# Pacing of the indirect row scatters into the expert slots in the mixture phase

A Trainium2 kernel in raw Bass, reviewed for correctness before it was run.

## The reference

~~~python
import numpy as np
import jax
import jax.numpy as jnp
def _softmax(x, axis=-1):
    return jax.nn.softmax(x, axis=axis)
def _gelu(x):
    return jax.nn.gelu(x, approximate=True)
def _silu(x):
    return jax.nn.silu(x)
def _sigmoid(x):
    return jax.nn.sigmoid(x)
def _layernorm(x, axis=-1, eps=1e-05):
    m = jnp.mean(x, axis=axis, keepdims=True)
    v = jnp.var(x, axis=axis, keepdims=True)
    return (x - m) / jnp.sqrt(v + eps)
def _scatter_add(tgt, idx, src, axis=0):
    return tgt.at[idx].add(src)
def _segment_sum(src, seg, n):
    return jax.ops.segment_sum(src, seg, n)
kernel_name = 'mk_flamingo_gated_d2_seqx_r4_f5c8e8'
def setup_inputs(seed: int=0):
    np.random.seed(seed)
    _w = jnp.asarray
    def _rec_inputs():
        import jax
        import jax.numpy as jnp
        _rk = jax.random.key(seed)
        x = -0.0002928 + 1 * jax.random.normal(jax.random.fold_in(_rk, 1), (4, 512, 256), jnp.float32)
        _lenS = 512 - jax.random.randint(jax.random.fold_in(_rk, 7), (4,), 0, max(1, 512 // 4) + 1, jnp.int32)
        _lenS2 = 512 - jax.random.randint(jax.random.fold_in(_rk, 8), (4,), 0, max(1, 512 // 4) + 1, jnp.int32)
        _ctx_1024P = jax.random.normal(jax.random.fold_in(_rk, 11), (4, 16, 256), jnp.float32)
        _ctx_1024c = jax.random.dirichlet(jax.random.fold_in(_rk, 511), 0.3 * jnp.ones((16,), jnp.float32), (4, 512))
        _ctx_1024t = jnp.einsum('bsk,bkd->bsd', _ctx_1024c, _ctx_1024P)
        _ctx_1024t = _ctx_1024t * jax.lax.rsqrt(jnp.mean(jnp.square(_ctx_1024t)) + 1e-12) * 0.953939
        ctx_1024 = -1.39393e-06 + 0.999914 * (_ctx_1024t + 0.3 * jax.random.normal(jax.random.fold_in(_rk, 611), (4, 512, 256), jnp.float32))
        _validS = jnp.arange(512)[None, :] < _lenS[:, None]
        _validS2 = jnp.arange(512)[None, :] < _lenS2[:, None]
        _causal = jnp.tril(jnp.ones((512, 512), dtype=bool))
        mask_BxS2_bk1 = jnp.broadcast_to(_validS2[:, :], (4, 512))
        mask_SxS2_fk1 = jnp.where(jnp.broadcast_to(_validS2[0:1, :], (512, 512)), 1.0, 0.0).astype(jnp.float32)
        _g = jax.random.normal(jax.random.fold_in(_rk, 9001), (2, 2), jnp.float32)
        _g = jnp.sign(_g) * jnp.maximum(jnp.abs(_g), 1.0) + (_g == 0) * 1.0
        g_xattn = _g[0]
        g_ffn = _g[1]
        return (x, ctx_1024, mask_BxS2_bk1, mask_SxS2_fk1, g_xattn, g_ffn)
    x, ctx_1024, mask_BxS2_bk1, mask_SxS2_fk1, g_xattn, g_ffn = _rec_inputs()
    def _L0_xattn_setup():
        import jax, jax.numpy as jnp
        import numpy as np
        B, S, D, H = (2, 512, 256, 16)
        DH = D // H
        key = jax.random.key(seed)
        ks = jax.random.split(key, 16)
        inp = {'query': jax.random.normal(ks[0], (B, S, D), jnp.float32), 'key': jax.random.normal(ks[1], (B, S, D), jnp.float32), 'value': jax.random.normal(ks[2], (B, S, D), jnp.float32), 'key_padding_mask': jnp.arange(S)[None, :] < jnp.array([S, S - 64])[:, None], 'relative_bias': jax.random.normal(ks[3], (1, H, S, S), jnp.float32) * 0.1}
        sc = 1.0 / np.sqrt(D)
        for i, n in enumerate(['q', 'k', 'v', 'o']):
            inp[f'W{n}'] = jax.random.normal(ks[4 + 2 * i], (D, D), jnp.float32) * sc
            inp[f'b{n}'] = jnp.zeros((D,), jnp.float32)
        return inp
    _L0_xattn_all = _L0_xattn_setup()
    _L0_xattn_in = {k: v for k, v in _L0_xattn_all.items() if k in ('relative_bias', 'Wq', 'bq', 'Wk', 'bk', 'Wv', 'bv', 'Wo', 'bo')}
    del _L0_xattn_all
    def _L0_ffn_setup():
        import jax, jax.numpy as jnp
        import numpy as np
        B, S, H = (8, 1024, 256)
        NAV = 128
        E = 8
        F = 2 * H
        key = jax.random.key(seed)
        ks = jax.random.split(key, 12)
        def w(k, shape, fan_in):
            return jax.random.normal(k, shape, dtype=jnp.float32) / np.sqrt(fan_in)
        return {'hidden_states': jax.random.normal(ks[0], (B, S, H), dtype=jnp.float32), 'Wp1': w(ks[1], (H, NAV), H), 'bp1': jnp.zeros((NAV,), jnp.float32), 'Wp2': w(ks[2], (NAV, E), NAV), 'bp2': jnp.zeros((E,), jnp.float32), 'W1': w(ks[3], (E, H, F), H), 'b1': jnp.zeros((E, F), jnp.float32), 'W2': w(ks[4], (E, F, H), F), 'b2': jnp.zeros((E, H), jnp.float32), 'Wo': w(ks[5], (H, H), H), 'bo': jnp.zeros((H,), jnp.float32)}
    _L0_ffn_all = _L0_ffn_setup()
    _L0_ffn_in = {k: v for k, v in _L0_ffn_all.items() if k in ('Wp1', 'bp1', 'Wp2', 'bp2', 'W1', 'b1', 'W2', 'b2', 'Wo', 'bo')}
    del _L0_ffn_all
    def _L1_xattn_setup():
        import jax, jax.numpy as jnp
        import numpy as np
        B, S, D, H = (2, 512, 256, 16)
        DEPTH = D // H
        def _split_heads(x):
            b, s, _ = x.shape
            return x.reshape(b, s, H, DEPTH).transpose(0, 2, 1, 3)
        key = jax.random.key(seed)
        ks = jax.random.split(key, 12)
        inp = {'xq': jax.random.normal(ks[0], (B, S, D), jnp.float32), 'xk': jax.random.normal(ks[1], (B, S, D), jnp.float32), 'xv': jax.random.normal(ks[2], (B, S, D), jnp.float32), 'mask': jnp.triu(jnp.ones((S, S), jnp.float32), k=1)}
        scale = 1.0 / np.sqrt(D)
        inp['Wq'] = jax.random.normal(ks[3], (D, D), jnp.float32) * scale
        inp['bq'] = jnp.zeros((D,), jnp.float32)
        inp['Wk'] = jax.random.normal(ks[4], (D, D), jnp.float32) * scale
        inp['bk'] = jnp.zeros((D,), jnp.float32)
        inp['Wv'] = jax.random.normal(ks[5], (D, D), jnp.float32) * scale
        inp['bv'] = jnp.zeros((D,), jnp.float32)
        inp['Wo'] = jax.random.normal(ks[6], (D, D), jnp.float32) * scale
        inp['bo'] = jnp.zeros((D,), jnp.float32)
        return inp
    _L1_xattn_all = _L1_xattn_setup()
    _L1_xattn_in = {k: v for k, v in _L1_xattn_all.items() if k in ('Wq', 'bq', 'Wk', 'bk', 'Wv', 'bv', 'Wo', 'bo')}
    del _L1_xattn_all
    def _L1_ffn_setup():
        import jax, jax.numpy as jnp
        import numpy as np
        HIDDEN_SIZE = 256
        NUM_EXPERTS = 8
        MOE_INTERMEDIATE_SIZE = 352
        NUM_EXPERTS_PER_TOK = 2
        SHARED_EXPERT_INTERMEDIATE_SIZE = 704
        B, T = (2, 256)
        W_SCALE = 0.02
        key = jax.random.key(seed)
        ks = jax.random.split(key, 8)
        H, E, I, SI = (HIDDEN_SIZE, NUM_EXPERTS, MOE_INTERMEDIATE_SIZE, SHARED_EXPERT_INTERMEDIATE_SIZE)
        return {'x': jax.random.normal(ks[0], (B, T, H), jnp.float32), 'gate_w': jax.random.normal(ks[1], (E, H), jnp.float32) * W_SCALE, 'experts_gate_up': jax.random.normal(ks[2], (E, 2 * I, H), jnp.float32) * W_SCALE, 'experts_down': jax.random.normal(ks[3], (E, H, I), jnp.float32) * W_SCALE, 'shared_gate_w': jax.random.normal(ks[4], (SI, H), jnp.float32) * W_SCALE, 'shared_up_w': jax.random.normal(ks[5], (SI, H), jnp.float32) * W_SCALE, 'shared_down_w': jax.random.normal(ks[6], (H, SI), jnp.float32) * W_SCALE, 'shared_expert_gate_w': jax.random.normal(ks[7], (1, H), jnp.float32) * W_SCALE}
    _L1_ffn_all = _L1_ffn_setup()
    _L1_ffn_in = {k: v for k, v in _L1_ffn_all.items() if k in ('gate_w', 'experts_gate_up', 'experts_down', 'shared_gate_w', 'shared_up_w', 'shared_down_w', 'shared_expert_gate_w')}
    del _L1_ffn_all
    return {'x': x, 'ctx_1024': ctx_1024, 'mask_BxS2_bk1': mask_BxS2_bk1, 'mask_SxS2_fk1': mask_SxS2_fk1, 'g_xattn': g_xattn, 'g_ffn': g_ffn, 'L0_xattn_relative_bias': _L0_xattn_in['relative_bias'], 'L0_xattn_Wq': _L0_xattn_in['Wq'], 'L0_xattn_bq': _L0_xattn_in['bq'], 'L0_xattn_Wk': _L0_xattn_in['Wk'], 'L0_xattn_bk': _L0_xattn_in['bk'], 'L0_xattn_Wv': _L0_xattn_in['Wv'], 'L0_xattn_bv': _L0_xattn_in['bv'], 'L0_xattn_Wo': _L0_xattn_in['Wo'], 'L0_xattn_bo': _L0_xattn_in['bo'], 'L0_ffn_Wp1': _L0_ffn_in['Wp1'], 'L0_ffn_bp1': _L0_ffn_in['bp1'], 'L0_ffn_Wp2': _L0_ffn_in['Wp2'], 'L0_ffn_bp2': _L0_ffn_in['bp2'], 'L0_ffn_W1': _L0_ffn_in['W1'], 'L0_ffn_b1': _L0_ffn_in['b1'], 'L0_ffn_W2': _L0_ffn_in['W2'], 'L0_ffn_b2': _L0_ffn_in['b2'], 'L0_ffn_Wo': _L0_ffn_in['Wo'], 'L0_ffn_bo': _L0_ffn_in['bo'], 'L1_xattn_Wq': _L1_xattn_in['Wq'], 'L1_xattn_bq': _L1_xattn_in['bq'], 'L1_xattn_Wk': _L1_xattn_in['Wk'], 'L1_xattn_bk': _L1_xattn_in['bk'], 'L1_xattn_Wv': _L1_xattn_in['Wv'], 'L1_xattn_bv': _L1_xattn_in['bv'], 'L1_xattn_Wo': _L1_xattn_in['Wo'], 'L1_xattn_bo': _L1_xattn_in['bo'], 'L1_ffn_gate_w': _L1_ffn_in['gate_w'], 'L1_ffn_experts_gate_up': _L1_ffn_in['experts_gate_up'], 'L1_ffn_experts_down': _L1_ffn_in['experts_down'], 'L1_ffn_shared_gate_w': _L1_ffn_in['shared_gate_w'], 'L1_ffn_shared_up_w': _L1_ffn_in['shared_up_w'], 'L1_ffn_shared_down_w': _L1_ffn_in['shared_down_w'], 'L1_ffn_shared_expert_gate_w': _L1_ffn_in['shared_expert_gate_w']}
def reference(x, ctx_1024, mask_BxS2_bk1, mask_SxS2_fk1, g_xattn, g_ffn, L0_xattn_relative_bias, L0_xattn_Wq, L0_xattn_bq, L0_xattn_Wk, L0_xattn_bk, L0_xattn_Wv, L0_xattn_bv, L0_xattn_Wo, L0_xattn_bo, L0_ffn_Wp1, L0_ffn_bp1, L0_ffn_Wp2, L0_ffn_bp2, L0_ffn_W1, L0_ffn_b1, L0_ffn_W2, L0_ffn_b2, L0_ffn_Wo, L0_ffn_bo, L1_xattn_Wq, L1_xattn_bq, L1_xattn_Wk, L1_xattn_bk, L1_xattn_Wv, L1_xattn_bv, L1_xattn_Wo, L1_xattn_bo, L1_ffn_gate_w, L1_ffn_experts_gate_up, L1_ffn_experts_down, L1_ffn_shared_gate_w, L1_ffn_shared_up_w, L1_ffn_shared_down_w, L1_ffn_shared_expert_gate_w):
    import jax
    import jax.numpy as jnp
    def _L0_xattn_ref(query, key, value, key_padding_mask, relative_bias, Wq, bq, Wk, bk, Wv, bv, Wo, bo):
        import jax, jax.numpy as jnp
        import numpy as np
        B, S, D, H = (2, 512, 256, 16)
        DH = D // H
        def split_heads(x):
            b, s, _ = x.shape
            return x.reshape(b, s, H, DH).transpose(0, 2, 1, 3)
        q = split_heads(query @ Wq.T + bq)
        k = split_heads(key @ Wk.T + bk)
        v = split_heads(value @ Wv.T + bv)
        scores = jnp.einsum('bhqd,bhkd->bhqk', q, k) / jnp.sqrt(jnp.asarray(DH, q.dtype))
        scores = scores + relative_bias
        scores = jnp.where(key_padding_mask[:, None, None, :], scores, -jnp.inf)
        attn = jax.nn.softmax(scores, axis=-1)
        out = jnp.einsum('bhqk,bhkd->bhqd', attn, v)
        out = out.transpose(0, 2, 1, 3).reshape(query.shape[0], query.shape[1], D)
        return out @ Wo.T + bo
    def _L0_ffn_ref(hidden_states, Wp1, bp1, Wp2, bp2, W1, b1, W2, b2, Wo, bo):
        import jax, jax.numpy as jnp
        import numpy as np
        B, S, H = (8, 1024, 256)
        NAV = 128
        E = 8
        F = 2 * H
        last = hidden_states[:, -1, :]
        logits = jax.nn.gelu(last @ Wp1 + bp1, approximate=False) @ Wp2 + bp2
        action_probs = jax.nn.softmax(logits, axis=-1)
        sel = jnp.argmax(action_probs, axis=-1)
        w1 = W1[sel]
        w2 = W2[sel]
        h = jax.nn.gelu(jnp.einsum('bsh,bhf->bsf', hidden_states, w1) + b1[sel][:, None, :], approximate=False)
        reasoned = jnp.einsum('bsf,bfh->bsh', h, w2) + b2[sel][:, None, :]
        out = reasoned @ Wo + bo
        return hidden_states + 0.3 * out
    def _L1_xattn_ref(xq, xk, xv, mask, Wq, bq, Wk, bk, Wv, bv, Wo, bo):
        import jax, jax.numpy as jnp
        import numpy as np
        B, S, D, H = (2, 512, 256, 16)
        DEPTH = D // H
        def _split_heads(x):
            b, s, _ = x.shape
            return x.reshape(b, s, H, DEPTH).transpose(0, 2, 1, 3)
        q = _split_heads(xq @ Wq + bq)
        k = _split_heads(xk @ Wk + bk)
        v = _split_heads(xv @ Wv + bv)
        logits = jnp.einsum('bhqd,bhkd->bhqk', q, k) / jnp.sqrt(jnp.float32(DEPTH))
        logits = logits + mask[None, None, :, :] * -1000000000.0
        weights = jax.nn.softmax(logits, axis=-1)
        attn = jnp.einsum('bhqk,bhkd->bhqd', weights, v)
        concat = attn.transpose(0, 2, 1, 3).reshape(xq.shape[0], -1, D)
        return concat @ Wo + bo
    def _L1_ffn_ref(x, gate_w, experts_gate_up, experts_down, shared_gate_w, shared_up_w, shared_down_w, shared_expert_gate_w):
        import jax, jax.numpy as jnp
        import numpy as np
        HIDDEN_SIZE = 256
        NUM_EXPERTS = 8
        MOE_INTERMEDIATE_SIZE = 352
        NUM_EXPERTS_PER_TOK = 2
        SHARED_EXPERT_INTERMEDIATE_SIZE = 704
        B, T = (2, 256)
        W_SCALE = 0.02
        Bx, Tx, H = x.shape
        E = gate_w.shape[0]
        I = experts_down.shape[2]
        x_flat = x.reshape(Bx * Tx, H)
        logits = x_flat @ gate_w.T
        scores = jax.nn.softmax(logits, axis=-1)
        _, topk_ids = jax.lax.top_k(scores, NUM_EXPERTS_PER_TOK)
        in_topk = jax.nn.one_hot(topk_ids, E, dtype=x.dtype).sum(axis=1)
        w = scores * in_topk
        gu = jnp.einsum('nh,eih->nei', x_flat, experts_gate_up)
        g, u = (gu[..., :I], gu[..., I:])
        h = jax.nn.silu(g) * u
        expert_out = jnp.einsum('nei,ehi->neh', h, experts_down)
        out = jnp.einsum('neh,ne->nh', expert_out, w)
        shared = jax.nn.silu(x_flat @ shared_gate_w.T) * (x_flat @ shared_up_w.T) @ shared_down_w.T
        shared_weight = jax.nn.sigmoid(x_flat @ shared_expert_gate_w.T)
        out = out + shared_weight * shared
        return out.reshape(Bx, Tx, H)
    x = x + jnp.tanh(g_xattn[0]) * _L0_xattn_ref(_layernorm(x, axis=-1), ctx_1024, ctx_1024, mask_BxS2_bk1, L0_xattn_relative_bias, L0_xattn_Wq, L0_xattn_bq, L0_xattn_Wk, L0_xattn_bk, L0_xattn_Wv, L0_xattn_bv, L0_xattn_Wo, L0_xattn_bo)
    x = x + jnp.tanh(g_ffn[0]) * _L0_ffn_ref(_layernorm(x, axis=-1), L0_ffn_Wp1, L0_ffn_bp1, L0_ffn_Wp2, L0_ffn_bp2, L0_ffn_W1, L0_ffn_b1, L0_ffn_W2, L0_ffn_b2, L0_ffn_Wo, L0_ffn_bo)
    x = x + jnp.tanh(g_xattn[1]) * _L1_xattn_ref(_layernorm(x, axis=-1), ctx_1024, ctx_1024, mask_SxS2_fk1, L1_xattn_Wq, L1_xattn_bq, L1_xattn_Wk, L1_xattn_bk, L1_xattn_Wv, L1_xattn_bv, L1_xattn_Wo, L1_xattn_bo)
    x = x + jnp.tanh(g_ffn[1]) * _L1_ffn_ref(_layernorm(x, axis=-1), L1_ffn_gate_w, L1_ffn_experts_gate_up, L1_ffn_experts_down, L1_ffn_shared_gate_w, L1_ffn_shared_up_w, L1_ffn_shared_down_w, L1_ffn_shared_expert_gate_w)
    return x
_drawn_inputs = setup_inputs
def setup_inputs(seed=0):
    import zlib
    import numpy as np
    out = dict(_drawn_inputs(seed))
    spreads = {'g_ffn': (-1.0, 0.6),
     'L0_xattn_bq': (0.0, 0.744),
     'L0_xattn_bk': (0.0, 0.8),
     'L0_xattn_bv': (0.0, 0.1),
     'L0_xattn_bo': (0.0, 0.1),
     'L0_ffn_bp1': (0.0, 0.1),
     'L0_ffn_bp2': (0.0, 0.1),
     'L0_ffn_b1': (0.0, 0.28),
     'L0_ffn_b2': (0.0, 0.1),
     'L0_ffn_bo': (0.0, 0.1),
     'L1_xattn_bq': (0.0, 0.1),
     'L1_xattn_bk': (0.0, 0.8),
     'L1_xattn_bv': (0.0, 0.1),
     'L1_xattn_bo': (0.0, 0.1)}
    factors = {'L0_xattn_relative_bias': 8.0,
     'L1_ffn_gate_w': 8.0,
     'L1_ffn_experts_gate_up': 8.0,
     'L1_ffn_experts_down': 8.0,
     'L1_ffn_shared_gate_w': 3.242,
     'L1_ffn_shared_up_w': 3.384,
     'L1_ffn_shared_down_w': 3.268,
     'L1_ffn_shared_expert_gate_w': 8.0}
    for name, (base, spread) in spreads.items():
        noise = np.random.default_rng([zlib.crc32(name.encode()), seed]).standard_normal(out[name].shape)
        drawn = base * np.exp(spread * noise) if base else spread * noise
        out[name] = jnp.asarray(drawn.astype(out[name].dtype))
    for name, factor in factors.items():
        out[name] = (out[name] * factor).astype(out[name].dtype)
    return out
~~~

## The kernel before

This version passed the check below.

Parts that the change does not touch are left out, as marked.

~~~python
from contextlib import ExitStack
import concourse.bass as bass
from concourse import mybir
ALU = mybir.AluOpType
ACT = mybir.ActivationFunctionType
F32 = mybir.dt.float32
BF16 = mybir.dt.bfloat16
U32 = mybir.dt.uint32
U8 = mybir.dt.uint8
I32 = mybir.dt.int32
P = 128
HP = P // 2
B, S, D = 4, 512, 256
H, DH = 16, 16
N = B * S
DC = D // P
TT = N // P
QT = S // P
E0, F0, NAV = 8, 512, 128
E1, I1, SI = 8, 352, 704
HG = 4
VW = 32
SCALE = 1.0 / DH ** 0.5
DW = D + 4
EPS = 1e-5
NEG = -1.0e30
MASK_C = -1000000000.0
RUNS = [(0, 3), (3, 2), (5, 1)]
KS = DH * 6
PARTS = 8
STORED = 48 * (4 * B // PARTS)
EARLY = 1
SLOT_TILES = -(-(2 * TT + E1 - 1) // 4) * 4
USED_TILES = 2 * TT + E1 - 1
LAST_STEP = USED_TILES - (SLOT_TILES - 4)
def chunks(n):
    return [(a, min(P, n - a)) for a in range(0, n, P)]
def load_context(eng, w, a, layer, ld):
    L = f"L{layer}_xattn_"
# ... lines 40 to 44 left out
def load_rest(eng, sb, w, at, a, layer, ld):
    L = f"L{layer}_xattn_"
# ... lines 47 to 81 left out
def projection_phase(nc, sem, sb, w, at, a, dram, layer, ld, tag):
# ... lines 83 to 92 left out
    NK = DC * B
    NT = 2 * NK
    NV = TT // 2
# ... lines 96 to 308 left out
def attention_phase(nc, sem, sb, at, dram, bias_dram, zeroed, tag):
    per_head_bias = bias_dram is not None
    K = KS + 1 if per_head_bias else KS
    LOADS = 2 * len(RUNS) + (1 if per_head_bias else 0)
# ... lines 313 to 327 left out
    GROUPS = H // HG
    M = HG * B
# ... lines 330 to 723 left out
def routed_ffn_phase(nc, sem, sb, f, args, prefetch, tag):
# ... lines 725 to 727 left out
    FC = F0 // P
    with nc.Block() as block:
        @block.tensor
        def _(pe):
            def up(b, mo):
                n = b * FC + mo
                if mo == 0:
                    pe.wait_ge(f.loaded[b % 2], 64 * (b // 2 + 1))
                if n >= 4:
                    pe.wait_ge(gelu_done, n - 3)
                for c in range(DC):
                    last = nc.tensor.matmul(sb.ps[:, n % 4, :], f.w1[:, b % 2, c, mo * P:(mo + 1) * P],
                                            sb.xT[:, c, b * S:(b + 1) * S], start=(c == 0), stop=(c == DC - 1))
                last.then_inc(up_done, 1)
            def down(b):
                pe.wait_ge(gelu_done, FC * (b + 1))
                for mo in range(DC):
                    if b >= 1:
                        pe.wait_ge(down_kept, DC * (b - 1) + mo + 1)
                    for c in range(FC):
                        last = nc.tensor.matmul(sb.ps[:, 4 + mo, :], f.w2[:, b % 2, c, mo * P:(mo + 1) * P],
                                                f.h[:, b % 2, c, :], start=(c == 0), stop=(c == FC - 1))
                    last.then_inc(down_done, 1)
            def project(b):
                pe.wait_ge(down_kept, DC * (b + 1))
                for v in range(2):
                    if b >= 1:
                        pe.wait_ge(added, 2 * (b - 1) + v + 1)
                    for i in range(2):
                        t = 2 * v + i
                        for c in range(DC):
                            last = nc.tensor.matmul(sb.ps[:, 6 + v, i * D:(i + 1) * D],
                                                    f.rT[:, c, t * P:(t + 1) * P], f.wo[:, c, :],
                                                    start=(c == 0), stop=(c == DC - 1))
                    last.then_inc(out_done, 1)
            for mo in range(FC):
                up(0, mo)
            for b in range(B):
                if b < B - 1:
                    up(b + 1, 0)
                down(b)
                if b < B - 1:
                    up(b + 1, 1)
                project(b)
                for mo in range(2, FC) if b < B - 1 else ():
                    up(b + 1, mo)
        @block.scalar
        def _(act):
            for b in range(B):
                act.wait_ge(f.loaded[b % 2], 64 * (b // 2 + 1))
                for mo in range(FC):
                    n = b * FC + mo
                    act.wait_ge(up_done, n + 1)
                    if b >= 2 and mo == 0:
                        act.wait_ge(down_done, DC * (b - 1))
                    nc.scalar.activation(f.h[:, b % 2, mo, :], sb.ps[:, n % 4, :], ACT.Gelu,
                                         bias=f.b1[:, b % 2, mo:mo + 1]).then_inc(gelu_done, 1)
        @block.vector
        def _(dve):
            for b in range(B):
                for mo in range(DC):
                    dve.wait_ge(down_done, DC * b + mo + 1)
                    if b >= 1 and mo == 0:
                        dve.wait_ge(out_done, 2 * b)
                    nc.vector.tensor_scalar(f.rT[:, mo, :], sb.ps[:, 4 + mo, :], f.b2[:, b % 2, mo:mo + 1], None,
                                            ALU.add).then_inc(down_kept, 1)
                for v in range(2):
                    t = QT * b + 2 * v
                    dve.wait_ge(out_done, 2 * b + v + 1)
                    dve.wait_ge(hid_added, 2 * (2 * b + v + 1))
                    xs = sb.x[:, t:t + 2, :].rearrange("p a d -> p (a d)")
                    nc.vector.scalar_tensor_tensor(xs, sb.ps[:, 6 + v, :], f.gate03, xs,
                                                   ALU.mult, ALU.add).then_inc(added, 1)
        @block.gpsimd
        def _(pool):
            for v in range(TT // 2):
                xs, hs = sb.x[:, 2 * v:2 * v + 2, :], f.gh[:, v % 2, :, :]
                nc.gpsimd.tensor_tensor(xs, xs, f.bo[:, :].unsqueeze(1).to_broadcast([P, 2, D]),
                                        ALU.add).then_inc(hid_added, 1)
                if v >= 2:
                    pool.wait_ge(hid_added, 2 * (v - 1))
                nc.gpsimd.tensor_scalar(hs, sb.tok[:, 2 * v:2 * v + 2, 0:D], f.gate, None, ALU.mult).then_inc(f.scaled, 1)
                pool.wait_ge(f.scaled, v + 1)
                pool.wait_ge(hid_added, 2 * v + 1)
                nc.gpsimd.tensor_tensor(xs, xs, hs, ALU.add).then_inc(hid_added, 1)
        @block.sync
        def _(sp):
            for b in range(2, B):
                sp.wait_ge(down_done, DC * (b - 1))
                sp.wait_ge(down_kept, DC * (b - 1))
                load_routed(sp, f, args, b)
            prefetch(sp)
def load_routed(sp, f, args, b):
    e = sp.value_load(f.idx[b:b + 1, 0:1], min_val=0, max_val=E0 - 1)
    for dst, src in ((f.w1, args["L0_ffn_W1"]), (f.w2, args["L0_ffn_W2"])):
        sp.dma_start(dst[:, b % 2, :, :], src[bass.ds(e, 1), :, :].rearrange("e (c p) f -> (e p) c f", p=P)
                     ).then_inc(f.loaded[b % 2], 16)
    for dst, src in ((f.b1, args["L0_ffn_b1"]), (f.b2, args["L0_ffn_b2"])):
        sp.dma_start(dst[:, b % 2, :], src[bass.ds(e, 1), :, :].rearrange("e p c -> (e p) c")
                     ).then_inc(f.loaded[b % 2], 16)
def mixture_phase(nc, sem, sb, m, args, scr, zeroed, out):
    E, IC, ST = E1, chunks(I1), SLOT_TILES
    UP = B * len(IC)
    logits_kept, exp_done = sem("logits_kept"), sem("scores_exp")
    shared_gate, hot_ready, ranks_done = sem("shared_gate"), sem("hot_ready"), sem("ranks_done")
    slots_ready, scattered = sem("slots_ready"), sem("scattered")
    chain = sem("route_chain")
    half_loaded = m.half_loaded
    experts_loaded = sem("experts_loaded")
    s_up, s_silu, s_prod = sem("shared_up"), sem("shared_silu"), sem("shared_prod")
    s_down, x_added = sem("shared_down"), sem("x_added")
    padded = sem("padded")
    xg_loaded = [sem(f"xg_loaded{i}") for i in range(4)]
    x_turned = sem("x_turned")
    xT_kept = sem("xT_kept")
    up_done = sem("up_done")
    silu_done = sem("silu_done")
    prod_done = sem("prod_done")
    h_turned = sem("h_turned")
    hT_kept = sem("hT_kept")
    down_done = sem("down_done")
    y_kept = sem("y_kept")
    y_stored = [sem(f"y_stored{i}") for i in range(4)]
    y_loaded = [sem(f"y_loaded{b}") for b in range(B)]
    id_kept, rows_named = sem("id_kept"), sem("rows_named")
    y_added = sem("y_added")
    out_done = sem("out_done")
    def shared_tile(half, b, i):
        return half * UP + b * len(IC) + i
    early_blocks = [(0, b) for b in range(B)] + [(1, b) for b in range(EARLY)]
    late_blocks = [(1, b) for b in range(EARLY, B)]
    def down_bank(half, b, q):
        return 4 + (q if (half, b) in late_blocks else q % 2)
    def tiles(eng, body):
        body(0, True, False)
        with eng.Fori(1, ST // 4 - 1) as it:
            body(it, False, False)
        body(ST // 4 - 1, False, True)
    def step_tiles(last):
        return LAST_STEP if last else 4
    with nc.Block() as block:
        @block.sync
        def _(sp):
            for e in range(E):
                sp.dma_start(m.gu[:, e, :, :], args["gate_up"][e].rearrange("(c p) f -> p c f", p=P)
                             ).then_inc(experts_loaded, 16)
            for i, (a, n) in enumerate(IC):
                sp.dma_start(m.dn[0:n, :, i, :], args["down"][0:E, a:a + n, :].rearrange("e p f -> p e f")
                             ).then_inc(experts_loaded, 16)
            sp.wait_ge(scattered, 16 * 2 * TT)
            def slot_tile(buf, it, u):
                return buf.rearrange("(i u p) d -> i u p d", u=4, p=P)[
                    bass.ds(it, 1), u, :, :].rearrange("i p d -> (i p) d")
            def body(it, first, last):
                for u in range(step_tiles(last)):
                    sp.wait_ge(x_turned, it * 4 + (u + 1))
                    sp.wait_ge(id_kept, it * 4 + (u + 1))
                    sp.dma_start(m.xg[:, u, :], slot_tile(scr.xs, it, u)).then_inc(xg_loaded[u], 16)
            tiles(sp, body)
            for u in range(4):
                sp.wait_ge(y_stored[u], 16 * (ST // 4 - (0 if u < LAST_STEP else 1)))
            for b in range(B):
                for c in range(2):
                    sp.dma_start(m.yg[c][:, QT * b:QT * (b + 1), 0:D],
                                 scr.ys[c * N + b * S:c * N + (b + 1) * S, :].rearrange("(t p) d -> p t d", p=P)
                                 ).then_inc(y_loaded[b], 16)
            for b in range(B):
                sp.wait_ge(y_added, 2 * QT * (b + 1))
                sp.wait_ge(x_added, TT + QT * (b + 1))
                sp.dma_start(out[b].rearrange("(t p) d -> p t d", p=P), sb.x[:, b * QT:(b + 1) * QT, :]
                             ).then_inc(out_done, 16)
            sp.wait_ge(out_done, 16 * B)
        @block.gpsimd
        def _(pool):
            nc.gpsimd.memset(m.tri[:, 0, :], 1.0).then_inc(padded, 1)
            pool.wait_ge(padded, 1)
            nc.gpsimd.memset(m.tri[:, 1, :], 1.0).then_inc(padded, 1)
            pool.wait_ge(padded, 2)
            nc.gpsimd.affine_select(out=m.tri[:, 0, :], in_=m.tri[:, 0, :], compare_op=ALU.is_gt, fill=0.0,
                                    base=0, pattern=[[1, P]], channel_multiplier=-1).then_inc(padded, 1)
            pool.wait_ge(padded, 3)
            nc.gpsimd.iota(m.count_i[:, :], pattern=[[1, ST]], base=0, channel_multiplier=0).then_inc(padded, 1)
            pool.wait_ge(padded, 4)
            nc.gpsimd.tensor_copy(m.count[:, :], m.count_i[:, :]).then_inc(padded, 1)
            pool.wait_ge(padded, 5)
            nc.gpsimd.memset(m.hs[:, :, I1:len(IC) * P], 0.0).then_inc(padded, 1)
            pool.nop().then_inc(x_turned, 4)
            pool.nop().then_inc(id_kept, 4)
            nc.gpsimd.memset(sb.tok[:, :, D:DW], 0.0).then_inc(rows_named, 1)
            pool.wait_ge(rows_named, 1)
            nc.gpsimd.iota(sb.tok[:, :, D].bitcast(I32), pattern=[[P, TT]], base=0,
                           channel_multiplier=1).then_inc(rows_named, 1)
            pool.wait_ge(rows_named, 2)
            pool.wait_ge(zeroed, 16 * (H // HG + 1))
            pool.wait_ge(slots_ready, 1)
            for c in range(2):
                if c == 1:
                    pool.wait_ge(scattered, 16 * TT)
                    nc.gpsimd.iota(sb.tok[:, :, D].bitcast(I32), pattern=[[P, TT]], base=N,
                                   channel_multiplier=1).then_inc(rows_named, 1)
                    pool.wait_ge(rows_named, 3)
                for t in range(TT):
                    pool.indirect_dma_start(
                        out=scr.xs, out_offset=bass.IndirectOffsetOnAxis(ap=m.slot[:, c, t:t + 1], axis=0),
                        in_=sb.tok[:, t, :], in_offset=None).then_inc(scattered, 16)
            def keep_id(it, u):
                pool.wait_ge(xg_loaded[u], (it + 1) * 16)
                if it:
                    pool.wait_ge(y_stored[u], it * 16)
                nc.gpsimd.tensor_copy(m.id[:, u:u + 1], m.xg[:, u, D:D + 1].bitcast(U32)).then_inc(id_kept, 1)
            def scatter_y(it, u):
                pool.wait_ge(id_kept, it * 4 + (u + 1 + 4))
                pool.wait_ge(y_kept, it * 4 + (u + 1 + 2))
                pool.indirect_dma_start(
                    out=scr.ys, out_offset=bass.IndirectOffsetOnAxis(ap=m.id[:, u:u + 1], axis=0),
                    in_=m.y[:, u, :], in_offset=None).then_inc(y_stored[u], 16)
            def body(it, first, last):
                for u in range(step_tiles(last)):
                    keep_id(it, u)
                    if u:
                        scatter_y(it, u - 1)
                    elif not first:
                        scatter_y(it - 1, 3)
                if last:
                    scatter_y(it, LAST_STEP - 1)
            for it in range(ST // 4):
                body(it, it == 0, it == ST // 4 - 1)
        @block.tensor
        def _(pe):
            pe.nop().then_inc(up_done, 2)
            pe.nop().then_inc(h_turned, 2)
            pe.nop().then_inc(down_done, 2)
            def shared_up(half, b):
                for i, (a, n) in enumerate(IC):
                    k = shared_tile(half, b, i)
                    if k >= 2:
                        pe.wait_ge(s_prod, k - 1)
                    for g in range(2):
                        for c in range(DC):
                            last = nc.tensor.matmul(sb.ps[0:n, 2 * (k % 2) + g, :],
                                                    m.sgu[:, half, c, g * I1 + a:g * I1 + a + n],
                                                    sb.xT[:, c, b * S:(b + 1) * S], start=(c == 0), stop=(c == DC - 1))
                    last.then_inc(s_up, 1)
            def shared_down(half, b):
                pe.wait_ge(s_prod, half * UP + (b + 1) * len(IC))
                for q in range(QT):
                    d = half * TT + b * QT + q
                    if (half, b) in late_blocks:
                        pe.wait_ge(x_added, d - 3)
                    elif d >= 2:
                        pe.wait_ge(x_added, d - 1)
                    for i, (a, n) in enumerate(IC):
                        last = nc.tensor.matmul(sb.ps[:, down_bank(half, b, q), 0:D], m.h[0:n, b % 2, i, q * P:(q + 1) * P],
                                                m.sdn[0:n, half, i, :], start=(i == 0), stop=(i == len(IC) - 1))
                    last.then_inc(s_down, 1)
            pe.wait_ge(half_loaded[0], 16 * (1 + len(IC)))
            shared_up(0, 0)
            shared_up(0, 1)
            pe.wait_ge(logits_kept, 1)
            shared_down(0, 0)
            pe.wait_ge(hot_ready, 1)
            pe.wait_ge(padded, 3)
            hot = m.hot[:, 2, :, :].rearrange("p t e -> p (t e)")
            nc.tensor.matmul(sb.ps[:, 6, 0:TT * E], m.tri[:, 0, :], hot, start=True, stop=True)
            nc.tensor.matmul(sb.ps[:, 7, 0:TT * E], m.tri[:, 1, :], hot, start=True, stop=True).then_inc(ranks_done, 1)
            pe.wait_ge(half_loaded[1], 16 * (1 + len(IC)))
            for n in range(2, len(early_blocks)):
                shared_up(*early_blocks[n])
                shared_down(*early_blocks[n - 1])
            shared_down(*early_blocks[-1])
            def turn_x(it, u):
                pe.wait_ge(xg_loaded[u % 4], (it + (u // 4 + 1)) * 16)
                pe.wait_ge(xT_kept, it * 4 + (u + 1))
                for c in range(DC):
                    last = nc.tensor.transpose(sb.ps[:, 4, c * P:(c + 1) * P], m.xg[:, u % 4, c * P:(c + 1) * P],
                                               sb.ident[:, :])
                last.then_inc(x_turned, 1)
            def up(it, u, e):
                pe.wait_ge(xT_kept, it * 4 + (u + 2))
                pe.wait_ge(prod_done, it * 4 + (u + 1))
                for g in range(2):
                    for c in range(DC):
                        last = nc.tensor.matmul(
                            sb.ps[:, 2 * (u % 2) + g, 0:I1], m.xgT[:, u % 2, c, :],
                            m.gu[:, bass.ds(e, 1), c, g * I1:(g + 1) * I1].rearrange("p e f -> p (e f)"),
                            start=(c == 0), stop=(c == DC - 1))
                last.then_inc(up_done, 1)
            def turn_h(it, u):
                pe.wait_ge(prod_done, it * 4 + (u + 3))
                pe.wait_ge(hT_kept, it * 4 + (u + 1))
                for i in range(len(IC)):
                    last = nc.tensor.transpose(sb.ps[:, 5, i * P:(i + 1) * P], m.hs[:, u % 2, i * P:(i + 1) * P],
                                               sb.ident[:, :])
                last.then_inc(h_turned, 1)
            def down(it, u, e):
                pe.wait_ge(hT_kept, it * 4 + (u + 2))
                pe.wait_ge(y_kept, it * 4 + (u + 1))
                for i, (a, n) in enumerate(IC):
                    last = nc.tensor.matmul(sb.ps[:, 6 + u % 2, 0:D], m.hT[0:n, u % 2, i, :],
                                            m.dn[0:n, bass.ds(e, 1), i, :].rearrange("p e f -> p (e f)"),
                                            start=(i == 0), stop=(i == len(IC) - 1))
                last.then_inc(down_done, 1)
            def expert_of(it, u):
                col = m.tile_expert[0:1, :].rearrange("p (i u) -> p i u", u=4)[:, bass.ds(it, 1), u]
                return pe.value_load(col, min_val=0, max_val=E - 1)
            pe.wait_ge(experts_loaded, 16 * (E + len(IC)))
            pe.wait_ge(slots_ready, 1)
            pe.wait_ge(padded, 6)
            pe.wait_ge(s_prod, len(early_blocks) * len(IC))
            pe.wait_ge(x_added, len(early_blocks) * QT)
            turn_x(0, 0)
            def body(it, first, last):
                earlier = None if first else expert_of(it - 1, 3)
                for u in range(step_tiles(last)):
                    expert = expert_of(it, u)
                    if not (first and u == 0):
                        turn_h(it, u - 1)
                    up(it, u, expert)
                    if not (last and u == LAST_STEP - 1):
                        turn_x(it, u + 1)
                    if not (first and u == 0):
                        down(it, u - 1, earlier)
                    earlier = expert
                if last:
                    turn_h(it, LAST_STEP - 1)
                    down(it, LAST_STEP - 1, earlier)
            tiles(pe, body)
            pe.wait_ge(prod_done, USED_TILES + 2)
            pe.wait_ge(hT_kept, USED_TILES + 1)
            shared_up(*late_blocks[0])
            pe.wait_ge(y_kept, USED_TILES + 2)
            for n in range(1, len(late_blocks)):
                shared_up(*late_blocks[n])
                shared_down(*late_blocks[n - 1])
            shared_down(*late_blocks[-1])
        @block.scalar
        def _(act):
            act.nop().then_inc(xT_kept, 1)
            act.nop().then_inc(hT_kept, 1)
            act.wait_ge(chain, 1)
            nc.scalar.activation(m.e[:, :, :], m.e[:, :, :], ACT.Exp).then_inc(exp_done, 1)
            nc.scalar.activation(m.sw[:, :], m.lg[:, :, E], ACT.Sigmoid).then_inc(shared_gate, 1)
            def shared_silu(blocks):
                for half, b in blocks:
                    for i, (a, n) in enumerate(IC):
                        k = shared_tile(half, b, i)
                        act.wait_ge(s_up, k + 1)
                        if k >= 2:
                            act.wait_ge(s_prod, k - 1)
                        nc.scalar.activation(m.g[0:n, k % 2, :], sb.ps[0:n, 2 * (k % 2), :],
                                             ACT.Silu).then_inc(s_silu, 1)
            def keep_x(it, u):
                act.wait_ge(x_turned, it * 4 + (u + 1 + 4))
                act.wait_ge(up_done, it * 4 + (u + 1))
                nc.scalar.activation(m.xgT[:, u % 2, :, :].rearrange("p c s -> p (c s)"), sb.ps[:, 4, 0:D],
                                     ACT.Copy).then_inc(xT_kept, 1)
            def silu(it, u):
                act.wait_ge(up_done, it * 4 + (u + 1 + 2))
                nc.scalar.activation(m.gs[:, u % 2, :], sb.ps[:, 2 * (u % 2), 0:I1], ACT.Silu).then_inc(silu_done, 1)
            def keep_h(it, u):
                act.wait_ge(h_turned, it * 4 + (u + 1 + 2))
                act.wait_ge(down_done, it * 4 + (u + 1))
                nc.scalar.activation(m.hT[:, u % 2, :, :].rearrange("p i s -> p (i s)"),
                                     sb.ps[:, 5, 0:len(IC) * P], ACT.Copy).then_inc(hT_kept, 1)
            shared_silu(early_blocks)
            keep_x(0, 0)
            def body(it, first, last):
                for u in range(step_tiles(last)):
                    if not (first and u == 0):
                        keep_h(it, u - 1)
                    silu(it, u)
                    if not (last and u == LAST_STEP - 1):
                        keep_x(it, u + 1)
                if last:
                    keep_h(it, LAST_STEP - 1)
            tiles(act, body)
            shared_silu(late_blocks)
        @block.vector
        def _(dve):
            dve.nop().then_inc(prod_done, 2)
            dve.nop().then_inc(y_kept, 2)
            steps, adds = [0], [0]
            def link(ins):
                steps[0] += 1
                ins.then_inc(chain, 1)
                dve.wait_ge(chain, steps[0])
            def by_expert(col):
                return col.to_broadcast([P, TT, E])
            def gating():
                lg = sb.ps[:, 4, 0:TT * 16].rearrange("p (t w) -> p t w", w=16)
                dve.wait_ge(m.logits_done, 1)
                nc.vector.tensor_copy(m.lg[:, :, :], lg[:, :, 0:E + 1]).then_inc(logits_kept, 1)
                dve.wait_ge(logits_kept, 1)
                for t in range(TT):
                    last = nc.vector.max(m.top[:, t, :], m.lg[:, t, 0:E])
                last.then_inc(logits_kept, 1)
                dve.wait_ge(logits_kept, 2)
                link(nc.vector.tensor_tensor(m.e[:, :, :], m.lg[:, :, 0:E], by_expert(m.top[:, :, 0:1]), ALU.subtract))
                dve.wait_ge(exp_done, 1)
                link(nc.vector.tensor_reduce(m.sum[:, :], m.e[:, :, :], mybir.AxisListType.X, ALU.add))
                link(nc.vector.reciprocal(m.rsum[:, :], m.sum[:, :]))
                link(nc.vector.tensor_tensor(m.e[:, :, :], m.e[:, :, :], by_expert(m.rsum[:, :].unsqueeze(2)), ALU.mult))
                for t in range(TT):
# ... lines 1131 to 1242 left out
def build(nc, a, out):
    ctx = ExitStack()
    with ctx:
        names = [0]
        layer_sems, used = [ctx.enter_context(ExitStack())], []
        def sem(name):
            used.append(layer_sems[0].enter_context(nc.semaphore(name)))
            return used[-1]
        def buffers(stack):
            def made(name, shape, dt):
                names[0] += 1
                return stack.enter_context(nc.sbuf_tensor(f"{name}_{names[0]}", shape, dt))
            return made
        def dram(name, shape, dt):
            return nc.dram_tensor(name, shape, dt, kind="Internal").ap()
# ... lines 1258 to 1272 left out
        sb.ps = ctx.enter_context(nc.psum_tensor("ps", [P, 8, 512], F32))
# ... lines 1274 to 1281 left out
        def input_loads(layer):
            ld, made = Names(), lambda name: ctx.enter_context(nc.semaphore(f"L{layer}_{name}_loaded"))
# ... lines 1284 to 1447 left out
def kernel(**inputs):
# ... lines 1449 to 1481 left out
    for name, v in laid.items():
        v = _np.ascontiguousarray(v)
        arrays[f"in_{name}"] = v
        args[name] = nc.dram_tensor(f"in_{name}", v.shape, _mybir.dt.from_np(v.dtype), kind="ExternalInput").ap()
    out = nc.dram_tensor("out_0", (B, S, D), F32, kind="ExternalOutput").ap()
# ... lines 1487 to 1490 left out
~~~

## The change

The mixture phase scatters every token row twice, once per chosen expert, into the slot buffer `scr.xs` with indirect DMAs issued from the Pool queue. The change bounds how many of these scatters are outstanding. From the third tile of each pass on, Pool waits on `scattered` until all but one of the scatters issued so far have been counted, so that about two are in flight at a time. The addresses, the data and the completion wait of the reader stay as they were.

~~~diff
--- before.py
+++ after.py
@@ -926,8 +926,10 @@
                     nc.gpsimd.iota(sb.tok[:, :, D].bitcast(I32), pattern=[[P, TT]], base=N,
                                    channel_multiplier=1).then_inc(rows_named, 1)
                     pool.wait_ge(rows_named, 3)
                 for t in range(TT):
+                    if t >= 2:
+                        pool.wait_ge(scattered, 16 * (c * TT + t - 1))
                     pool.indirect_dma_start(
                         out=scr.xs, out_offset=bass.IndirectOffsetOnAxis(ap=m.slot[:, c, t:t + 1], axis=0),
                         in_=sb.tok[:, t, :], in_offset=None).then_inc(scattered, 16)
             def keep_id(it, u):
~~~

## The check

The check is the build for the chip, then a run in the instruction-level simulator with its race detector on. The run must end, and the outputs must be finite and agree with the reference within bounds. The ways it can end:

A. it passes
B. a data race: two accesses to the same memory (SBUF, PSUM or DRAM) that nothing orders, a PSUM bank conflict among them
C. a semaphore race: a wait that different increments can meet, or an increment or clear that is not ordered with a wait and can change what the wait sees
D. deadlock or hang: instructions wait on each other for ever, whether the build finds the cycle, the simulator stops, or the run times out
E. NaN or inf turns up in an output or on the way
F. wrong values: finite, but they differ from the reference by more than the check allows
G. a read of memory that was never written or still holds another tile's data, or an access out of bounds
H. the build refuses the kernel: no space, an operand or instruction that the hardware rules do not allow, or a check of the builder such as low-precision accumulation
I. the chip stops the program with an error

## The review, before the run

The only new instruction is `pool.wait_ge(scattered, 16 * (c * TT + t - 1))`, issued for `t >= 2` in both passes. TT = 2048 / 128 = 16, so there are 32 scatters and `scattered` ends at 512.

**Deadlock.** Before tile t of pass c, c·16 + t scatters have been issued, and the wait asks for one fewer.
- c=0, t=2: 2 issued, asks 16 of a possible 32.
- c=0, t=15: 15 issued, asks 224 of 240.
- c=1, t=2: 18 issued, asks 272 of 288.
- c=1, t=15: 31 issued, asks 480 of 496.

Every target is reachable without a later instruction. Pool holds nothing that an earlier scatter needs: `slots_ready`, `zeroed` and `rows_named` are waited on before the loop. No hang.

**Memory.** The new wait only delays work.
- `sb.tok[:, :, D]` is rewritten for c=1 behind `pool.wait_ge(scattered, 16 * TT)`. Exactly 16 scatters have been issued there, so 256 means that all of them have landed.
- SP reads `scr.xs` behind `sp.wait_ge(scattered, 16 * 2 * TT)`, which is the full count of 32 scatters.
- `m.slot` is read only. Distinct slots were already scattered concurrently before the change.
- No shape, dtype, index, PSUM bank or arithmetic changes, so NaN, wrong values and build refusals have no new source.

**Semaphore meaning.** This is the doubtful place. All 32 scatters increment the one semaphore `scattered`. In the version before, each wait on it asked for everything issued so far (256 of 256, then 512 of 512), so each value had one meaning.

The new waits ask for less than everything issued. At c=0, t=2, scatters 0 and 1 are both in flight, nothing orders their completion, and the wait asks for 16. Scatter 0 can supply that, scatter 1 can supply it, or a mixture such as 9 from one and 7 from the other can.

The Trainium skill's DMA page says that the 16 engines finish independently, that DMAs of one queue are not ordered in completion, and that two in-flight DMAs sharing a semaphore can satisfy a wait before the earlier one has landed. It advises one semaphore per in-flight slot.

The ambiguity continues on later trips. At t=3 the wait asks 32 with scatters 0, 1 and 2 issued. The t=2 wait does not establish which of 0 and 1 is done. At c=1, t=2 the base of 256 is certain, but the 16 above it can come from scatter 16 or 17.

Nothing reuses a buffer on the strength of these waits, so the data stay correct. A detector that checks semaphores themselves would still object, because different increments can meet the same wait.

**How the rest of the kernel does it.** Where part of a DMA stream is awaited, it uses one semaphore per slot: `xg_loaded[u]`, `y_stored[u]`, `y_loaded[b]`, `f.loaded[b % 2]`. `keep_id` waits for `y_stored[u]` to reach `it * 16` before that slot scatters again, so one scatter per semaphore is in flight. `experts_loaded`, `half_loaded` and `out_done` are waited on at their full counts in the code shown. The new line is the only visible wait below the number issued on a shared DMA semaphore.

**What could save it.** The detector might treat the DMAs of the single Pool queue as completing in order, or ignore a wait that guards no memory. No line of the kernel supports either. Two alternating semaphores, each with one scatter in flight, would give the same window without ambiguity.

The place that deserves the least trust is the wait at c=0, t=2.

Chances: A 24%, B 3%, C 69%, D 1%, E 0.5%, F 1%, G 0.5%, H 1%.

Forecast: C

## The result

The version failed with a semaphore race.

~~~text
SemaphoreRace: Pool (I-12942) waits for semaphore $177 scattered >= 16, which can be met by Pool (I-12936) (incremented it to 16) and also by Pool (I-12939) (incremented it to 32): on hardware the wait may pass after either.
~~~

## The repair

A later version passed the same check. Against the failing version:

~~~diff
--- before.py
+++ after.py
@@ -824,19 +824,19 @@
                      ).then_inc(f.loaded[b % 2], 16)
     for dst, src in ((f.b1, args["L0_ffn_b1"]), (f.b2, args["L0_ffn_b2"])):
         sp.dma_start(dst[:, b % 2, :], src[bass.ds(e, 1), :, :].rearrange("e p c -> (e p) c")
                      ).then_inc(f.loaded[b % 2], 16)
 def mixture_phase(nc, sem, sb, m, args, scr, zeroed, out):
     E, IC, ST = E1, chunks(I1), SLOT_TILES
     UP = B * len(IC)
     logits_kept, exp_done = sem("logits_kept"), sem("scores_exp")
     shared_gate, hot_ready, ranks_done = sem("shared_gate"), sem("hot_ready"), sem("ranks_done")
-    slots_ready, scattered = sem("slots_ready"), sem("scattered")
+    slots_ready, scattered = sem("slots_ready"), [sem(f"scattered{i}") for i in range(2)]
     chain = sem("route_chain")
     half_loaded = m.half_loaded
     experts_loaded = sem("experts_loaded")
     s_up, s_silu, s_prod = sem("shared_up"), sem("shared_silu"), sem("shared_prod")
     s_down, x_added = sem("shared_down"), sem("x_added")
     padded = sem("padded")
     xg_loaded = [sem(f"xg_loaded{i}") for i in range(4)]
     x_turned = sem("x_turned")
     xT_kept = sem("xT_kept")
@@ -868,19 +868,20 @@
     with nc.Block() as block:
         @block.sync
         def _(sp):
             for e in range(E):
                 sp.dma_start(m.gu[:, e, :, :], args["gate_up"][e].rearrange("(c p) f -> p c f", p=P)
                              ).then_inc(experts_loaded, 16)
             for i, (a, n) in enumerate(IC):
                 sp.dma_start(m.dn[0:n, :, i, :], args["down"][0:E, a:a + n, :].rearrange("e p f -> p e f")
                              ).then_inc(experts_loaded, 16)
-            sp.wait_ge(scattered, 16 * 2 * TT)
+            for i in range(2):
+                sp.wait_ge(scattered[i], 16 * TT)
             def slot_tile(buf, it, u):
                 return buf.rearrange("(i u p) d -> i u p d", u=4, p=P)[
                     bass.ds(it, 1), u, :, :].rearrange("i p d -> (i p) d")
             def body(it, first, last):
                 for u in range(step_tiles(last)):
                     sp.wait_ge(x_turned, it * 4 + (u + 1))
                     sp.wait_ge(id_kept, it * 4 + (u + 1))
                     sp.dma_start(m.xg[:, u, :], slot_tile(scr.xs, it, u)).then_inc(xg_loaded[u], 16)
             tiles(sp, body)
@@ -916,28 +917,29 @@
             nc.gpsimd.memset(sb.tok[:, :, D:DW], 0.0).then_inc(rows_named, 1)
             pool.wait_ge(rows_named, 1)
             nc.gpsimd.iota(sb.tok[:, :, D].bitcast(I32), pattern=[[P, TT]], base=0,
                            channel_multiplier=1).then_inc(rows_named, 1)
             pool.wait_ge(rows_named, 2)
             pool.wait_ge(zeroed, 16 * (H // HG + 1))
             pool.wait_ge(slots_ready, 1)
             for c in range(2):
                 if c == 1:
-                    pool.wait_ge(scattered, 16 * TT)
+                    for i in range(2):
+                        pool.wait_ge(scattered[i], 16 * TT // 2)
                     nc.gpsimd.iota(sb.tok[:, :, D].bitcast(I32), pattern=[[P, TT]], base=N,
                                    channel_multiplier=1).then_inc(rows_named, 1)
                     pool.wait_ge(rows_named, 3)
                 for t in range(TT):
                     if t >= 2:
-                        pool.wait_ge(scattered, 16 * (c * TT + t - 1))
+                        pool.wait_ge(scattered[t % 2], 16 * (c * TT // 2 + t // 2))
                     pool.indirect_dma_start(
                         out=scr.xs, out_offset=bass.IndirectOffsetOnAxis(ap=m.slot[:, c, t:t + 1], axis=0),
-                        in_=sb.tok[:, t, :], in_offset=None).then_inc(scattered, 16)
+                        in_=sb.tok[:, t, :], in_offset=None).then_inc(scattered[t % 2], 16)
             def keep_id(it, u):
                 pool.wait_ge(xg_loaded[u], (it + 1) * 16)
                 if it:
                     pool.wait_ge(y_stored[u], it * 16)
                 nc.gpsimd.tensor_copy(m.id[:, u:u + 1], m.xg[:, u, D:D + 1].bitcast(U32)).then_inc(id_kept, 1)
             def scatter_y(it, u):
                 pool.wait_ge(id_kept, it * 4 + (u + 1 + 4))
                 pool.wait_ge(y_kept, it * 4 + (u + 1 + 2))
                 pool.indirect_dma_start(
~~~

## Why

**The fault.** The change adds `pool.wait_ge(scattered, 16 * (c * TT + t - 1))` in front of each scatter with `t >= 2`. Every scatter still ends in `.then_inc(scattered, 16)`. All 32 scatters (TT = 16, two passes) therefore count on one semaphore, and the new wait asks for one scatter fewer than have been issued.

**How the message comes about.** The value 16 arises from only one of the new waits:
- In pass c=0 they ask 16, 32, …, 224 for t = 2 to 15.
- In pass c=1 they ask 272 to 480.

So "scattered >= 16" is the wait at c=0, t=2. In code order only two increments precede it, from the scatters of t=0 and t=1. These take the semaphore to 16 and to 32, which are the two values the message gives for I-12936 and I-12939.

No wait stands between those two scatters, because the guard starts at `t >= 2`. Both may be in flight, either may complete first, and either completion meets the wait. The wait therefore does not say which scatter, if either, has finished. The checker's words are "on hardware the wait may pass after either".

The earlier version had only two waits on `scattered` in the code shown:
- 256, after 16 scatters had been issued.
- 512, the total of all 32 scatters.

Each asked for the full count, so each needed every increment it covered.

**What the repair does.** `scattered` becomes two semaphores, and tile t increments `scattered[t % 2]`. The wait before tile t becomes `pool.wait_ge(scattered[t % 2], 16 * (c * TT // 2 + t // 2))`. At that point exactly `c * 8 + t // 2` scatters have been issued on that semaphore, so the wait asks for all of them:
- c=0, t=2: one issued on `scattered[0]`, asks 16.
- c=0, t=3: one issued on `scattered[1]`, asks 16.
- c=1, t=2: nine issued on `scattered[0]`, asks 144.
- c=1, t=15: fifteen issued on `scattered[1]`, asks 240.

Each semaphore now has at most one scatter in flight when its wait is reached, and only one set of increments can meet the wait. The window of two scatters in flight remains. The wait before tile t now means that tile t-2 has landed. This cures the ambiguity rather than hiding it.

**The other repaired lines.** The two loops over `range(2)` follow from the split. Before the second `iota` into `sb.tok`, each semaphore must reach `16 * TT // 2` = 128. Before SP reads `scr.xs`, each must reach `16 * TT` = 256. Together these are the same full counts as the old 256 and 512. They keep the data ordering but were not at fault.

**What is not settled.** The message names only the first ambiguous wait. The arithmetic gives the waits at t=3 and later, and those of c=1, the same shape, but no report on them is shown. Removing the added wait returns the version that passed. Whether the pacing gains any time is not shown.

## On a chip

On the code shown, the data would not be harmed: `sb.tok` is renamed only behind the full 256 and `scr.xs` is read only behind the full 512, so the loose wait would only make the pacing inexact. The mechanism itself is real, since the Trainium skill's page "DMA: Bandwidth & Descriptors" states that two in-flight DMAs sharing a semaphore can satisfy a wait before the earlier one has fully landed. A kernel that reused a buffer on such a wait could therefore lose data. No run on a chip is shown.

## The review in hindsight

The review was right in both cause and letter. The step that decided it was comparing each wait's value with the number of scatters issued at that moment: "The new waits ask for less than everything issued. At c=0, t=2, scatters 0 and 1 are both in flight, nothing orders their completion, and the wait asks for 16." That is the wait and the pair of increments in the tool's message.

It also kept two questions apart. It closed the data side with the full-count waits of 256 and 512, which gave a low chance for a data race. It then asked separately whether a wait's value had a single meaning.

Setting the new line against `xg_loaded[u]` and `y_stored[u]` showed the convention it departed from. The remedy it named, two alternating semaphores with one scatter in flight on each, is the form of the repair that passed. No real flaw stands out.

## What to carry to other kernels

When a change adds a wait to a stream of DMAs, compare its value with the total increments issued on that semaphore at that point. If it asks for less while two or more of those DMAs are in flight, and nothing orders the later ones behind those it counts, it does not show that any particular one has landed, whether or not a buffer depends on it. To keep a window of n DMAs, use n semaphores in rotation and wait for the full count on the one about to be reused. Then bring every other wait on the old semaphore to full counts on all n.
